# A change to a kernel

A Trainium2 kernel in raw Bass. Each change is traced through the code before it is run; then its result is given, and at the end why.

## The inputs

From the reference program:

~~~python
kernel_name = 'mk_perceiver_d1_seqx_r4_7cbc0b'
~~~

The reference program's inputs, by name, type and shape:

~~~text
x: float32 [32, 32, 256]
ctx_768: float32 [32, 257, 192]
mask_BxS2_bf1: bool [32, 257]
L0_xattn_Wq: float32 [256, 256]
L0_xattn_Wk: float32 [192, 256]
L0_xattn_Wv: float32 [192, 256]
L0_xattn_Wo: float32 [256, 256]
L0_attn_w_qkvff: float32 [1280, 256]
L0_attn_w_gated: float32 [256, 256]
L0_attn_b_gated: float32 [256]
L0_attn_w_proj: float32 [256, 256]
L0_attn_b_proj: float32 [256]
L0_attn_gn_w: float32 [256]
L0_attn_gn_b: float32 [256]
L0_attn_w_ff: float32 [256, 512]
L0_attn_rms_w: float32 [256]
L0_ffn_W1: float32 [1024, 256]
L0_ffn_b1: float32 [1024]
L0_ffn_W2: float32 [256, 1024]
L0_ffn_b2: float32 [256]
~~~

## The kernel

This version passes the check below. Parts that the changes do not touch are left out, as marked.

~~~python
from contextlib import ExitStack
import numpy as np
import concourse.bass as bass
from concourse import mybir
F32, F16, BF16, U8 = mybir.dt.float32, mybir.dt.float16, mybir.dt.bfloat16, mybir.dt.uint8
ALU = mybir.AluOpType
ACT = mybir.ActivationFunctionType
AX_X = mybir.AxisListType.X
B, S, C = 32, 32, 256
M, CC = 257, 192
H, HD = 16, 16
G, A = 4, 4
MF = 256
TB = 4
T = B // TB
P = 128
KR = CC - P
FF = 1024
BIG = 2.0 ** 126
HUGE = 3.0e38
EPS = 1e-5
SLOTS = 5
PASSED = {}
PE_PLAN = {0: [("T2", 2)], 2: [("O2", 3)], 4: [("ST", 2)], 5: [("Y", 2)], 6: [("XT", -1)], 7: [("Q", -1)],
           8: [("OT", 1)], 9: [("WO", 1), ("YT", 2)], 11: [("ACC", 2)], 12: [("T", 1)], 14: [("QK", 1)],
           15: [("G", 1)], 16: [("FF", 1), ("T3", 2)], 17: [("VR", 1)], 18: [("Ha", 2)], 19: [("Hb", 2)]}
ACT_PLAN = {6: [("y_squares", 2), ("XT", -1)], 7: [("Q", -1)], 10: [("squares_sum", 1)],
            12: [("T", 1)], 16: [("G", 1), ("T3", 2)], 17: [("VR", 1), ("FF", 1)], 18: [("Ha", 2)],
            19: [("Hb", 2)]}
DVE_PLAN = {0: [("Hb", 3), ("T2", 2)], 3: [("O2", 3), ("q_stats", -1)], 4: [("ST", 2)], 5: [("q_norm", -1), ("Y", 2)],
            6: [("y_variance", 2)], 8: [("OT", 1), ("y_norm", 2)], 9: [("WO", 1), ("YT", 2)], 10: [("norm", 1)],
            11: [("rms_norm", 1), ("ACC", 2)], 12: [("T", 1), ("ffn_norm", 2)],
            14: [("QK", 1)], 15: [("G", 1)], 16: [("T3", 2)], 17: [("gate", 1)], 19: [("Ha", 2)]}
POOL_PLAN = {0: [("low_b", 3), ("r_queries", 2)], 4: [("q_norm", -1)], 6: [("y_rstd", 2)],
             9: [("norm", 1)], 11: [("nrm", 1), ("ffn_norm", 2)], 12: [("out_bias", 2), ("residual", 1)],
             15: [("qk_sum", 1)], 17: [("gates", 1)], 18: [("v_blocks", 1)], 19: [("low_a", 2)]}
JOBS = {0: {3 + i: ("qkvff", i) for i in range(6)} | {9: ("gated", 0), 12: ("means", 0)},
        1: {0: ("w1", 0), 1: ("w1", 1), 2: ("w2", 0), 3: ("w2", 1), 4: ("wff", 0), 10: ("proj", 0)}}
ORDER = [(step, slot) for step in JOBS for slot in JOBS[step]]
JOB_COUNT = {place: number for number, place in enumerate(ORDER)}
TERNARY = {13: (0, 0), 14: (0, 1), 16: (1, 0), 17: (1, 1)}
FIRST_STEP = {15: "XT", 16: "Q"}
def job_of(t, slot, inside):
    if not inside and (t, slot) in JOB_COUNT:
        return JOB_COUNT[t, slot], *JOBS[t][slot]
    return None
def placed(t, b, later, inside):
    tile, place = t + (b + later) // TB, (b + later) % TB
    return (tile, place) if inside or 0 <= tile < T else None
def due(plan, slot, t, inside):
    first = not inside and t == 0
    if first and FIRST_STEP.get(slot) in [name for stages in plan.values() for name, _ in stages]:
        yield FIRST_STEP[slot], 1
    for name, lag in plan.get(slot, []):
        if first and name in FIRST_STEP.values():
            continue
        if inside or 0 <= t - lag < T:
            yield name, t - lag
def run_steps(engine, step):
    for t in range(3):
        step(t)
    with engine.Fori(3, T - 1) as t:
        step(t, True)
    for t in range(T - 1, T + 3):
        step(t)
def need(engine, semaphore, value):
    if isinstance(value, int) and value <= 0:
        return
    engine.wait_ge(semaphore, value)
def apart(engine, *waits):
    waits = [w for w in waits if not (isinstance(w[1], int) and w[1] <= 0)]
    for semaphore, value in waits:
        engine.wait_ge(semaphore, value)
    if any(not isinstance(value, int) for _, value in waits):
        engine.sem_inc(PASSED[engine], 1)
def block_kernel(nc, d, out, vl_dram, mask_dram):
    with ExitStack() as ctx:
        def sb(name, shape, dt=F32):
            return ctx.enter_context(nc.sbuf_tensor(name, shape, dt))
        def ps(name, shape):
            return ctx.enter_context(nc.psum_tensor(name, shape, F32))
        sems = {}
        def sem(name):
            if name not in sems:
                sems[name] = ctx.enter_context(nc.semaphore(name))
            return sems[name]
        ident = sb("ident", [P, P])
        ident16 = sb("ident16", [P, P], F16)
        ones = sb("ones", [P, P])
        halves = sb("halves", [P, 2, G * TB])
        cos_t = sb("cos_t", [P, 2 * C])
        sin_t = sb("sin_t", [P, 2 * C])
        decay = sb("decay", [P, 2, 2 * P])
        head_mask = sb("head_mask", [P, A])
        batch_mask = sb("batch_mask", [P, TB])
        wq = sb("wq", [P, 2, C])
        wkv32 = sb("wkv32", [P, 4, C])
        wkv_hi = sb("wkv_hi", [P, 4, C], F16)
        wkv_lo = sb("wkv_lo", [P, 4, C], F16)
        wo = sb("wo", [P, 2, C])
        qkvff_n = sb("qkvff_n", [P, 10, C])
        gated_n = sb("gated_n", [P, 2, C])
        proj_n = sb("proj_n", [P, 2, C])
        ff_n = sb("ff_n", [P, 2, 2 * C])
        w1_n = sb("w1_n", [P, 8, C])
        w2_n = sb("w2_n", [P, 2, FF])
        rms = sb("rms", [P, 2])
        b_gate = sb("b_gate", [P, 2])
        gn_w = sb("gn_w", [P, 2])
        gn_b = sb("gn_b", [P, 2])
        gn_w2 = sb("gn_w2", [P, 2])
        gn_b2 = sb("gn_b2", [P, 2])
        b1 = sb("b1", [P, 8])
        b_proj = sb("b_proj", [P, C])
        b2 = sb("b2", [P, C])
        qkvff_hi = sb("qkvff_hi", [P, 2, 5 * C], F16)
        qkvff_lo = sb("qkvff_lo", [P, 2, 5 * C], F16)
        gated_hi = sb("gated_hi", [P, 2, C], F16)
        gated_lo = sb("gated_lo", [P, 2, C], F16)
        wff = sb("wff", [P, 4, C])
        wproj = sb("wproj", [P, 2, C])
        w1_t = sb("w1_t", [P, 8, C], F16)
        w2_t = sb("w2_t", [P, 2, FF], F16)
        below = sb("below", [P, 2 * FF], F16)
        scratch = sb("scratch", [P, 2 * FF])
        w1 = sb("w1", [P, 2, FF], F16)
        w2 = sb("w2", [P, 8, C], F16)
        abs_sum = sb("abs_sum", [P, 2])
        mean_abs = sb("mean_abs", [P, 2])
        thr_up = sb("thr_up", [P, 2])
        thr_down = sb("thr_down", [P, 2])
        last_n = sb("last_n", [B, CC])
        last_t = sb("last_t", [P, 2, B])
        k_last = sb("k_last", [P, 2, B])
        v_last = sb("v_last", [B, C])
        vl = sb("vl", [P, B, 64])
        xq = sb("xq", [P, C])
        q_stats = sb("q_stats", [P, 6])
        q_mv = sb("q_mv", [P, 2])
        q_ve = sb("q_ve", [P, 1])
        q_rstd = sb("q_rstd", [P, 1])
        xnq = sb("xnq", [P, C])
        xq_t = sb("xq_t", [P, 2, P])
        q_t = sb("q_t", [P, 2, P])
        qbd = sb("qbd", [P, 2, TB, A, S])
        ctx_s = sb("ctx_s", [P, TB, 2, CC + KR])
        mask_u8 = sb("mask_u8", [B, M], U8)
        mask_all = sb("mask_all", [B, M], BF16)
        mask_b = sb("mask_b", [P, TB, M], BF16)
        c_hi = sb("c_hi", [P, 2, 4, P], F16)
        c_lo = sb("c_lo", [P, 2, 2, P], F16)
        k_t = sb("k_t", [P, 2, 2, M])
        v_s = sb("v_s", [P, TB, 2, G, 2, 64], F16)
        sm = sb("sm", [P, G, M])
        neg_max = sb("neg_max", [P, G])
        prob = sb("prob", [P, 2, G, M])
        sums = sb("sums", [P, TB, G])
        p_hi = sb("p_hi", [P, 2, 4, P], F16)
        p_lo = sb("p_lo", [P, 2, 4, P], F16)
        rsum = sb("rsum", [P, 2, G])
        last_pv = sb("last_pv", [P, TB, G, HD])
        o_raw = sb("o_raw", [P, 2, G, HD])
        o_sum = sb("o_sum", [P, 2, G, HD])
        o_c = sb("o_c", [P, TB, 64])
        o_t = sb("o_t", [P, 2, TB, S])
        xr = sb("xr", [P, C])
        x1 = sb("x1", [P, C])
        stats = sb("stats", [P, 6])
        mv = sb("mv", [P, 2])
        var_eps = sb("var_eps", [P, 1])
        rstd = sb("rstd", [P, 1])
        xn = sb("xn", [P, C])
        squares = sb("squares", [P, C])
        sum_sq = sb("sum_sq", [P, 1])
        nrm = sb("nrm", [P, 1])
        nrm_c = sb("nrm_c", [P, 1])
        rnrm = sb("rnrm", [P, 1])
        xu = sb("xu", [P, C])
        x_hi = sb("x_hi", [P, 4, P], F16)
        x_lo = sb("x_lo", [P, 4, P], F16)
        gate_b = sb("gate_b", [P, 2, P])
        gate_th = sb("gate_th", [P, 2, P])
        gate = sb("gate", [P, 2, P])
        gate_w = sb("gate_w", [P, 2, P])
        gate_o = sb("gate_o", [P, 2, P])
        below2 = scratch.bitcast(F16)[:, 0:2 * FF]
        qk_cos, qk_sin = scratch[:, 0:512], scratch[:, 512:1024]
        qk = scratch[:, 1024:1536].rearrange("p (k n) -> p k n", k=4)
        qk_t = scratch[:, 1536:2048].rearrange("p (k n) -> p k n", k=4)
        rbd = w2_n[:, 0, :].rearrange("p (m b a r) -> p m b a r", m=2, b=TB, a=A)
        vr = sb("vr", [P, C])
        vbd = w2_n[:, 1, :].rearrange("p (g b n) -> p g b n", g=G, b=TB)
        ff_g = sb("ff_g", [P, 4, P])
        st = sb("st", [P, 2, 2, P])
        y_sum = sb("y_sum", [P, TB * G])
        y_mean = sb("y_mean", [P, TB * G])
        y_ctr = sb("y_ctr", [P, TB * G, HD])
        y_sq = sb("y_sq", [P, TB * G, HD])
        y_ss = sb("y_ss", [P, TB * G])
        y_ve = sb("y_ve", [P, TB * G])
        y_rstd = sb("y_rstd", [P, TB * G])
        y_n = sb("y_n", [P, TB, G, HD])
        y_g = sb("y_g", [P, 2, TB, S])
        y_t = sb("y_t", [P, 2, TB, S])
        x_res = sb("x_res", [P, C])
        x_resb = sb("x_resb", [P, C])
        x2 = sb("x2", [P, C])
        f_stats = sb("f_stats", [P, 6])
        f_mv = sb("f_mv", [P, 2])
        f_ve = sb("f_ve", [P, 1])
        f_rstd = sb("f_rstd", [P, 1])
        f_xn = sb("f_xn", [P, C])
        f_hi = sb("f_hi", [P, 2, P], F16)
        f_lo = sb("f_lo", [P, 2, P], F16)
        h_g = w1_n[:, 0:4, :].rearrange("p k (i n) -> p (k i) n", i=2)
        h_hi = w1_t[:, 0:4, :].rearrange("p k (i n) -> p (k i) n", i=2)
        h_lo = w1_t[:, 4:8, :].rearrange("p k (i n) -> p (k i) n", i=2)
        x2b = sb("x2b", [P, C])
        y_out = sb("y_out", [P, C])
        p_ct = ps("p_ct", [P, 512])
        p_kv = ps("p_kv", [P, 512])
        p_s = [ps("p_s0", [P, 512]), ps("p_s1", [P, 512])]
        p_pt = ps("p_pt", [P, 512])
        p_o = ps("p_o", [P, 512])
        p_r = ps("p_r", [P, 1024])
        r0, r1 = p_r[:, 0:512], p_r[:, 512:1024]
        def ax(ap, n):
            return ap.unsqueeze(2).broadcast_to([ap.shape[0], ap.shape[1], n])
        def by_group(w, k):
            return [w[:, k, P * h + 64 * pair:P * h + 64 * pair + 64].rearrange("p (g e) -> p g e", g=G)
                    for pair in range(2) for h in range(2)]
        def load_kv_weights(engine, w, i):
            engine.dma_start(wkv32[:, i, :], d[w][0:P, :]).then_inc(sem(f"{w}_in"), 16)
            engine.dma_start(wkv32[0:64, i + 1, :], d[w][P:CC, :]).then_inc(sem(f"{w}_in"), 16)
            engine.dma_start(wkv32[64:P, i + 1, :], d[w][P:CC, :]).then_inc(sem(f"{w}_in"), 16)
        def bank_of(job):
            return r1 if job % 2 == 1 and job < 12 else r0
        def by_head(w):
            return [w.rearrange("p (g a e) -> p a g e", g=G, a=A)[:, a, :, :] for a in range(A)]
# ... lines 240 to 244 left out
            def load_context(t, b):
                n = 4 * t + b
                need(sp, sem("ct_done"), n - 3)
                src = d["ctx"][bass.ds(n, 1), 0:MF, :].rearrange("o (j p) c -> p (o j) c", p=P)
                sp.dma_start(ctx_s[:, b, :, 0:CC], src).then_inc(sem(f"ctx_in{b}"), 16)
                sp.dma_start(ctx_s[:, b, :, CC:], src[:, :, P:CC]).then_inc(sem(f"ctx_in{b}"), 16)
            def load_mask(t, b):
                n = 4 * t + b
                need(sp, sem("masked"), 4 * (n - 3))
                sp.dma_start(mask_b[:, b, :], mask_dram[bass.ds(n, 1), :].broadcast_to([P, M])
                             ).then_inc(sem(f"mask_in{b}"), 16)
            def load_xq(t):
                need(sp, sem("xnq_ready"), t)
                sp.dma_start(xq[:, :], x_rows[bass.ds(t * P, P), :]).then_inc(sem("xq_in"), 16)
# ... lines 259 to 278 left out
            def load_last_values(first, last, loaded):
                for a in range(A):
                    sp.dma_start(vl[32 * a:32 * a + 32, first:last, :],
                                 vl_dram[first:last, 64 * a:64 * a + 64].unsqueeze(0).broadcast_to([S, last - first, 64])
                                 ).then_inc(sem(loaded), 16)
# ... lines 284 to 333 left out
        def _(pe):
# ... lines 335 to 412 left out
            def heads_transposed(o, rows):
                for b in range(TB):
                    for pair in range(2):
                        half = slice(64 * pair, 64 * pair + 64)
                        last = mm(o[half, 64 * b:64 * b + 64], rows[b], ident[:, half], start=True, stop=True)
                return last
            def OT(u):
                apart(pe, (sem("oc_ready"), 2 * u + 2))
                last = heads_transposed(r1, [o_c[:, b, :] for b in range(TB)])
                last.then_inc(sem("ot_done"), 1)
            def WO(u):
                if isinstance(u, int) and u == 0:
                    pe.wait_ge(sem("wo_in"), 64)
                pe.wait_ge(sem("ot_ready"), u + 1)
                for h in range(2):
                    last = mm(r1[:, 0:C], o_t[:, h, :, :], wo[:, h, :], start=(h == 0), stop=(h == 1))
                last.then_inc(sem("wo_done"), 1)
# ... lines 430 to 438 left out
            def XT(u):
                pe.wait_ge(sem("xnq_ready"), u + 1)
                need(pe, sem("q_t_ready"), u)
                need(pe, sem("y_ctr_ready"), u - 2)
                for k in range(2):
                    last = nc.tensor.transpose(r0[:, P * k:P * k + P], xnq[:, P * k:P * k + P], ident[:, :])
                last.then_inc(sem("xt_done"), 1)
            def Q(u):
                pe.wait_ge(sem("xq_t_ready"), u + 1)
                for m in range(2):
                    for k in range(2):
                        last = mm(r0[:, P * m:P * m + P], wq[:, k, P * m:P * m + P], xq_t[:, k, :],
                                  start=(k == 0), stop=(k == 1))
                last.then_inc(sem("q_done"), 1)
            def hidden(u, bank, first):
                for m in range(4):
                    o, c = bank[:, P * m:P * m + P], slice(P * (first + m), P * (first + m) + P)
                    for k in range(2):
                        mm(o, w1[:, k, c], f_hi[:, k, :], start=(k == 0), stop=False)
                        last = mm(o, w1[:, k, c], f_lo[:, k, :], start=False, stop=(k == 1))
                last.then_inc(sem("h_done"), 1)
            def Ha(u):
                pe.wait_ge(sem("f_hi_ready"), u + 1)
                pe.wait_ge(sem("f_lo_ready"), u + 1)
                if not (isinstance(u, int) and u + 1 == T):
                    pe.wait_ge(sem("vr_ready"), u + 2)
                hidden(u, r1, 0)
            def Hb(u):
                if not (isinstance(u, int) and u + 1 == T):
                    pe.wait_ge(sem("ff_g_ready"), u + 2)
                hidden(u, r0, 4)
# ... lines 470 to 480 left out
            def three(o, cols):
                for k in range(2):
                    mm(o, x_hi[:, 2 + k, :], qkvff_hi[:, k, cols], start=(k == 0), stop=False)
                    mm(o, x_hi[:, 2 + k, :], qkvff_lo[:, k, cols], start=False, stop=False)
                    last = mm(o, x_lo[:, 2 + k, :], qkvff_hi[:, k, cols], start=False, stop=(k == 1))
                return last
            def QK(u):
                pe.wait_ge(sem("x_hi_ready"), u + 1)
                pe.wait_ge(sem("x_lo_ready"), u + 1)
                three(r1[:, :], slice(0, 2 * C)).then_inc(sem("qk_done"), 1)
# ... lines 491 to 499 left out
            def VR(u):
                pe.wait_ge(sem("qk_taken"), 3 * (u + 1))
                need(pe, sem("f_lo_ready"), u)
                three(r1[:, 0:C], slice(2 * C, 3 * C)).then_inc(sem("vr_done"), 1)
# ... lines 504 to 541 left out
            def Y(u):
# ... lines 543 to 548 left out
                last.then_inc(sem("y_done"), 1)
            def YT(u):
                more = not isinstance(u, int) or u + 3 < T
                apart(pe, (sem("y_n_ready"), u + 1), (sem("q_t_ready"), u + 4 if more else 0))
                last = heads_transposed(r0, [y_n[:, b, :, :] for b in range(TB)])
                last.then_inc(sem("yt_done"), 1)
            def ACC(u):
                pe.wait_ge(sem("y_t_ready"), u + 1)
                for e in range(4):
# ... lines 558 to 561 left out
            def weights(job, name, part):
# ... lines 563 to 613 left out
                last.then_inc(sem("job_done"), 1)
            stages = {"OT": OT, "WO": WO, "T3": T3, "XT": XT, "Q": Q, "T": TR, "G": GA, "QK": QK, "VR": VR, "Ha": Ha, "Hb": Hb,
                      "O2": O2, "FF": FFN, "T2": T2, "ST": ST, "Y": Y, "YT": YT, "ACC": ACC}
            pe.wait_ge(sem("ident_in"), 16)
            context_transposed(0, 0)
# ... lines 619 to 667 left out
        def _(act):
            def copy(o, i):
                return nc.scalar.activation(o, i, ACT.Copy)
            def context_high(t, b):
                n, par = 4 * t + b, b % 2
                act.wait_ge(sem("ct_done"), n + 1)
                need(act, sem("v_done"), n - 1)
                copy(c_hi[:, par, :, :], p_ct[:, :].rearrange("p (j n) -> p j n", j=4)).then_inc(sem("hi_done"), 1)
            def keys_out(t, b):
                n, par = 4 * t + b, b % 2
                act.wait_ge(sem("k_done"), n + 1)
                need(act, sem("s_done"), 4 * (n - 1))
                copy(k_t[:, par, :, 0:MF], p_kv[:, :].rearrange("p (m n) -> p m n", m=2)).then_inc(sem("kt_ready"), 1)
            def exps(t, b, g):
                n, par = 4 * t + b, b % 2
                act.wait_ge(sem("masked"), 4 * n + g + 1)
                if g == 0:
                    need(act, sem("pt_done"), 2 * (n - 1))
                    need(act, sem("last_pv_ready"), n - 1)
                    if par == 0:
                        need(act, sem("rsum_ready"), 2 * t + b // 2 - 1)
                nc.scalar.activation(prob[:, par, g, :], sm[:, g, :], ACT.Exp, bias=neg_max[:, g:g + 1], scale=-1.0,
                                     accum_out=sums[:, b, g:g + 1]).then_inc(sem("exp_done"), 1)
            def probs_high(t, b, pair):
                n = 4 * t + b
                act.wait_ge(sem("pt_done"), 2 * n + 1 + pair)
                need(act, sem("pv_done"), 2 * n - 1 + pair)
                copy(p_hi[:, pair, :, :], p_pt[:, :].rearrange("p (j n) -> p j n", j=4)
                     ).then_inc(sem(f"p_hi{pair}_ready"), 1)
            def values_high(t, b):
                n = 4 * t + b
                act.wait_ge(sem("v_done"), n + 1)
                need(act, sem("pv_done"), 2 * (n - 3))
                copy(v_s[:, b, :, :, 0, :], p_kv[:, :].rearrange("p (j g n) -> p j g n", j=2, g=G)
                     ).then_inc(sem("v_hi_ready"), 1)
            def XT(u):
                act.wait_ge(sem("xt_done"), u + 1)
                need(act, sem("q_done"), u)
                copy(xq_t[:, :, :], r0[:, 0:C].rearrange("p (k n) -> p k n", k=2)).then_inc(sem("xq_t_ready"), 1)
            def Q(u):
                act.wait_ge(sem("q_done"), u + 1)
                need(act, sem("qbd_ready"), 4 * u)
                copy(q_t[:, :, :], r0[:, 0:C].rearrange("p (k n) -> p k n", k=2)).then_inc(sem("q_t_ready"), 1)
            def T3(u):
                act.wait_ge(sem("t3_done"), u + 1)
                need(act, sem("h_done"), 2 * u)
                copy(f_hi[:, :, :], r1[:, 0:C].rearrange("p (k n) -> p k n", k=2)).then_inc(sem("f_hi_ready"), 1)
            def hidden(u, bank, first):
                act.wait_ge(sem("h_done"), 2 * u + 1 + first // 4)
                for m in range(4):
                    nc.scalar.activation(h_g[:, first + m, :], bank[:, P * m:P * m + P], ACT.Gelu,
                                         bias=b1[:, first + m:first + m + 1]).then_inc(sem("h_g_ready"), 1)
            def Ha(u):
                need(act, sem("h_lo_ready"), 2 * u)
                hidden(u, r1, 0)
            def Hb(u):
                hidden(u, r0, 4)
            def squares_sum(u):
                act.wait_ge(sem("xn_ready"), u + 1)
                need(act, sem("nrm_ready"), u)
                nc.scalar.activation(squares[:, :], xn[:, :], ACT.Square,
                                     accum_out=sum_sq[:, :]).then_inc(sem("ss_ready"), 1)
            def TR(u):
                act.wait_ge(sem("tr_done"), u + 1)
                need(act, sem("ff_done"), u)
                copy(x_hi[:, :, :], r0[:, :].rearrange("p (k n) -> p k n", k=4)).then_inc(sem("x_hi_ready"), 1)
            def GA(u):
                act.wait_ge(sem("gate_b_ready"), u + 1)
                need(act, sem("gate_ready"), u)
                nc.scalar.activation(gate_th[:, :, :], gate_b[:, :, :], ACT.Tanh,
                                     scale=0.5).then_inc(sem("gate_th_ready"), 1)
            def VR(u):
                act.wait_ge(sem("vr_done"), u + 1)
                need(act, sem("vbd_ready"), u)
                copy(vr[:, :], r1[:, 0:C]).then_inc(sem("vr_ready"), 1)
            def FFN(u):
                act.wait_ge(sem("ff_done"), u + 1)
                need(act, sem("acc_done"), u)
                nc.scalar.activation(ff_g[:, :, :], r0[:, :].rearrange("p (k n) -> p k n", k=4),
                                     ACT.Gelu).then_inc(sem("ff_g_ready"), 1)
            def y_squares(u):
                act.wait_ge(sem("y_ctr_ready"), u + 1)
                need(act, sem("y_ss_ready"), u)
                nc.scalar.activation(y_sq[:, :, :], y_ctr[:, :, :], ACT.Square).then_inc(sem("y_sq_ready"), 1)
# ... lines 752 to 822 left out
        def _(dve):
# ... lines 824 to 833 left out
            def values_low(t, b):
                n = 4 * t + b
                dve.wait_ge(sem("v_hi_ready"), n + 1)
                need(dve, sem("pv_done"), 2 * (n - 3))
                v.tensor_tensor(v_s[:, b, :, :, 1, :], p_kv[:, :].rearrange("p (j g n) -> p j g n", j=2, g=G),
                                v_s[:, b, :, :, 0, :], ALU.subtract).then_inc(sem("v_lo_ready"), 1)
            def mask_scores(t, b, g):
                n, par, half = 4 * t + b, b % 2, g % 2
                apart(dve, (sem("s_done"), 4 * n + g + 1), (sem(f"mask_in{b}"), 16 * (t + 1)),
                      (sem("exp_done"), 4 * (n - 1) + g + 1))
                v.tensor_tensor_reduce(sm[:, g, :], p_s[half][:, 0:M], mask_b[:, b, :], -(HD ** -0.5), HUGE,
                                       ALU.add, ALU.min, neg_max[:, g:g + 1]).then_inc(sem("masked"), 1)
            def probs_low(t, b, pair):
                n = 4 * t + b
                dve.wait_ge(sem(f"p_hi{pair}_ready"), n + 1)
                need(dve, sem("pv_done"), 2 * n - 1 + pair)
                v.tensor_tensor(p_lo[:, pair, :, :], p_pt[:, :].rearrange("p (j n) -> p j n", j=4),
                                p_hi[:, pair, :, :], ALU.subtract).then_inc(sem(f"p_lo{pair}_ready"), 1)
# ... lines 852 to 855 left out
                    need(dve, sem("oc_ready"), 2 * t + b // 2)
                    v.reciprocal(rsum[:, :, :], sums[:, b - 1:b + 1, :]).then_inc(sem("rsum_ready"), 1)
                dve.wait_ge(sem("pv_done"), 2 * n + 2)
                need(dve, sem("o_summed"), 2 * t + b // 2)
# ... lines 860 to 863 left out
            def statistics(u, x, st_, mv_, stats_sem, mv_sem, used_sem):
                need(dve, used_sem, u)
                v.bn_stats(st_[:, :], x[:, :]).then_inc(stats_sem, 1)
                apart(dve, (stats_sem, u + 1))
                v.bn_aggr(mv_[:, :], st_[:, :]).then_inc(mv_sem, 1)
            def q_stats_(u):
                dve.wait_ge(sem("xq_in"), 16 * (u + 1))
                statistics(u, xq, q_stats, q_mv, sem("q_stats_ready"), sem("q_mv_ready"), sem("xnq_ready"))
            def q_norm(u):
                dve.wait_ge(sem("q_rstd_ready"), u + 1)
                need(dve, sem("xt_done"), u)
                v.tensor_scalar(xnq[:, :], xq[:, :], q_mv[:, 0:1], q_rstd[:, 0:1], ALU.subtract, ALU.mult
                                ).then_inc(sem("xnq_ready"), 1)
            def OT(u):
                dve.wait_ge(sem("ot_done"), u + 1)
                need(dve, sem("wo_done"), u)
                v.tensor_copy(o_t[:, :, :, :], r1[:, 0:C].rearrange("p (b h r) -> p h b r", b=TB, h=2)
                              ).then_inc(sem("ot_ready"), 1)
            def WO(u):
                dve.wait_ge(sem("wo_done"), u + 1)
                dve.wait_ge(sem("xr_in"), 16 * (u + 1))
# ... lines 885 to 888 left out
            def T3(u):
                dve.wait_ge(sem("f_hi_ready"), u + 1)
                need(dve, sem("h_done"), 2 * u)
                v.tensor_tensor(f_lo[:, :, :], r1[:, 0:C].rearrange("p (k n) -> p k n", k=2), f_hi[:, :, :],
                                ALU.subtract).then_inc(sem("f_lo_ready"), 1)
            def norm(u):
                dve.wait_ge(sem("rstd_ready"), u + 1)
                need(dve, sem("tr_done"), u)
                need(dve, sem("xres_ready"), 2 * u)
                v.tensor_scalar(xn[:, :], x1[:, :], mv[:, 0:1], rstd[:, 0:1], ALU.subtract, ALU.mult
                                ).then_inc(sem("xn_ready"), 1)
# ... lines 900 to 907 left out
            def high_hidden(u, half):
                dve.wait_ge(sem("h_g_ready"), 8 * u + 4 * half + 4)
                if half == 0:
                    need(dve, sem("o2_done"), u)
                part = slice(4 * half, 4 * half + 4)
                v.tensor_copy(h_hi[:, part, :], h_g[:, part, :]).then_inc(sem("h_hi_ready"), 1)
            def Ha(u):
                high_hidden(u, 0)
            def Hb(u):
                high_hidden(u, 1)
            def TR(u):
                dve.wait_ge(sem("x_hi_ready"), u + 1)
                need(dve, sem("ff_done"), u)
                v.tensor_tensor(x_lo[:, :, :], r0[:, :].rearrange("p (k n) -> p k n", k=4), x_hi[:, :, :],
                                ALU.subtract).then_inc(sem("x_lo_ready"), 1)
            def T2(u):
                dve.wait_ge(sem("t2_done"), u + 1)
                need(dve, sem("st_done"), u)
                need(dve, sem("rbd_ready"), u)
                v.tensor_copy(qk_t[:, :, :], r1[:, :].rearrange("p (k n) -> p k n", k=4)).then_inc(sem("qk_t_ready"), 1)
            def GA(u):
                dve.wait_ge(sem("g_done"), u + 1)
                need(dve, sem("gate_ready"), u)
                v.tensor_tensor(gate_b[:, :, :], r0[:, 0:C].rearrange("p (h n) -> p h n", h=2), ax(b_gate[:, :], P),
                                ALU.add).then_inc(sem("gate_b_ready"), 1)
            def QK(u):
                dve.wait_ge(sem("qk_done"), u + 1)
                need(dve, sem("qk_ready"), u)
                v.tensor_tensor(qk_cos[:, :], r1[:, :], cos_t[:, :], ALU.mult).then_inc(sem("qk_taken"), 1)
                v.tensor_tensor(qk_sin[:, 0::2], r1[:, 1::2], sin_t[:, 0::2], ALU.mult).then_inc(sem("qk_taken"), 1)
                v.tensor_tensor(qk_sin[:, 1::2], r1[:, 0::2], sin_t[:, 1::2], ALU.mult).then_inc(sem("qk_taken"), 1)
            def gate_out(u):
                dve.wait_ge(sem("gate_th_ready"), u + 1)
                need(dve, sem("gate_w_ready"), u)
                need(dve, sem("gate_o_ready"), u)
                v.scalar_tensor_tensor(out=gate[:, :, :], in0=gate_th[:, :, :], scalar=1.0, in1=gate_b[:, :, :],
                                       op0=ALU.add, op1=ALU.mult).then_inc(sem("gate_ready"), 1)
            def O2(u):
                dve.wait_ge(sem("o2_done"), u + 1)
                dve.wait_ge(sem("x2b_ready"), u + 1)
                dve.wait_ge(sem("out_free"), 16 * (u + 1))
                v.tensor_tensor(y_out[:, :], r1[:, 0:C], x2b[:, :], ALU.add).then_inc(sem("y_ready"), 1)
            def ST(u):
                dve.wait_ge(sem("st_done"), u + 1)
                need(dve, sem("y_done"), u)
                for half in range(2):
                    v.tensor_tensor(st[:, half, :, :].rearrange("p m n -> p (m n)"),
                                    p_r[:, 512 * half:512 * half + 256], decay[:, half, :], ALU.mult
                                    ).then_inc(sem("st_ready"), 1)
            def Y(u):
                dve.wait_ge(sem("y_done"), u + 1)
                grouped = r0[:, 0:C].rearrange("p (i n) -> p i n", n=HD)
                v.tensor_reduce(y_sum[:, :], grouped, AX_X, ALU.add).then_inc(sem("y_sum_ready"), 1)
                dve.wait_ge(sem("y_sum_ready"), u + 1)
                v.tensor_scalar(y_mean[:, :], y_sum[:, :], 1.0 / HD, None, ALU.mult).then_inc(sem("y_mean_ready"), 1)
                dve.wait_ge(sem("y_mean_ready"), u + 1)
                need(dve, sem("y_sq_ready"), u)
                v.tensor_tensor(y_ctr[:, :, :], grouped, ax(y_mean[:, :], HD), ALU.subtract
                                ).then_inc(sem("y_ctr_ready"), 1)
            def y_variance(u):
                dve.wait_ge(sem("y_sq_ready"), u + 1)
                need(dve, sem("y_ve_ready"), u)
                v.tensor_reduce(y_ss[:, :], y_sq[:, :, :], AX_X, ALU.add).then_inc(sem("y_ss_ready"), 1)
            def y_norm(u):
                dve.wait_ge(sem("y_rstd_ready"), u + 1)
                need(dve, sem("yt_done"), u)
                v.tensor_tensor(y_n[:, :, :, :].rearrange("p b g n -> p g b n"),
                                y_ctr[:, :, :].rearrange("p (g b) n -> p g b n", g=G),
                                y_rstd[:, :].rearrange("p (g b) -> p g b", g=G).unsqueeze(3).broadcast_to([P, G, TB, HD]),
                                ALU.mult
                                ).then_inc(sem("y_n_ready"), 1)
            def YT(u):
                dve.wait_ge(sem("yt_done"), u + 1)
                dve.wait_ge(sem("gate_w_ready"), u + 1)
                need(dve, sem("acc_done"), u)
                v.tensor_tensor(y_g[:, :, :, :], r0[:, 0:C].rearrange("p (b h r) -> p h b r", b=TB, h=2),
                                gate_w[:, :, :].rearrange("p h (b r) -> p h b r", b=TB), ALU.mult
                                ).then_inc(sem("y_g_ready"), 1)
                dve.wait_ge(sem("y_g_ready"), u + 1)
                dve.wait_ge(sem("gate_o_ready"), u + 1)
                v.tensor_tensor(y_t[:, :, :, :].rearrange("p h b r -> p h (b r)"),
                                y_g[:, :, :, :].rearrange("p h b r -> p h (b r)"), gate_o[:, :, :], ALU.add
                                ).then_inc(sem("y_t_ready"), 1)
            def ACC(u):
                dve.wait_ge(sem("acc_done"), u + 1)
                dve.wait_ge(sem("xres_ready"), 2 * (u + 1))
                need(dve, sem("x2b_ready"), u)
                v.tensor_tensor(x2[:, :], r0[:, 0:C], x_resb[:, :], ALU.add).then_inc(sem("x2_ready"), 1)
                dve.wait_ge(sem("x2_ready"), u + 1)
                statistics(u, x2, f_stats, f_mv, sem("f_stats_ready"), sem("f_mv_ready"), sem("f_xn_ready"))
            def ffn_norm(u):
                dve.wait_ge(sem("f_rstd_ready"), u + 1)
                need(dve, sem("t3_done"), u)
                v.tensor_scalar(f_xn[:, :], x2[:, :], f_mv[:, 0:1], f_rstd[:, 0:1], ALU.subtract, ALU.mult
                                ).then_inc(sem("f_xn_ready"), 1)
            def ternary(i, half):
                w, tern, n = ((w1_n, w1_t, 4), (w2_n, w2_t, 1))[i]
                blocks = slice(n * half, n * half + n)
                cols = slice(FF * half, FF * half + FF)
                flat = w[:, blocks, :].rearrange("p k n -> p (k n)")
                if i == 0:
                    v.tensor_scalar(below[:, cols], flat, thr_down[:, 0:1], None, ALU.is_lt
                                    ).then_inc(sem("below_ready"), 1)
                    dve.wait_ge(sem("below_ready"), half + 1)
                else:
                    dve.wait_ge(sem("below2_ready"), half + 1)
                v.scalar_tensor_tensor(out=tern[:, blocks, :].rearrange("p k n -> p (k n)"), in0=flat,
                                       scalar=thr_up[:, i:i + 1], in1=(below if i == 0 else below2)[:, cols], op0=ALU.is_gt,
                                       op1=ALU.subtract).then_inc(sem("ternary_ready"), 1)
            def weights(job, name, part):
                bank = bank_of(job)
                dve.wait_ge(sem("job_done"), job + 1)
                dve.wait_ge(sem("job_hi"), job + 1)
                if name == "qkvff":
                    k, lot = part // 3, part % 3
                    w = 512 if lot < 2 else 256
                    cols = slice(512 * lot, 512 * lot + w)
                    last = v.scalar_tensor_tensor(out=qkvff_lo[:, k, cols], in0=bank[:, 0:w], scalar=rms[:, k:k + 1],
                                                  in1=qkvff_hi[:, k, cols], op0=ALU.mult, op1=ALU.subtract)
                elif name == "gated":
                    for k in range(2):
                        for o, i, hi in zip(by_group(gated_lo, k), by_head(bank[:, 256 * k:256 * k + 256]),
                                            by_group(gated_hi, k)):
                            last = v.tensor_tensor(o, i, hi, ALU.subtract)
                elif name == "wff":
                    last = v.tensor_copy(wff[:, 2:4, :], r1[:, :].rearrange("p (k n) -> p k n", k=2))
                elif name == "proj":
                    last = v.tensor_copy(wproj[:, 1, :], bank[:, C:2 * C])
                elif name == "w1":
                    last = v.tensor_copy(w1[:, part, 512:1024], bank.bitcast(F16)[:, 512:1024])
                elif name == "w2":
                    last = v.tensor_copy(w2[:, 4 * part + 2:4 * part + 4, :],
                                         bank.bitcast(F16)[:, 512:1024].rearrange("p (k n) -> p k n", k=2))
                else:
                    v.tensor_scalar(mean_abs[:, :], bank[:, 0:2], 1.0 / (FF * C), 1e-8, ALU.mult, ALU.max
                                    ).then_inc(sem("mean_abs_ready"), 1)
                    dve.wait_ge(sem("mean_abs_ready"), 1)
                    v.tensor_scalar(thr_up[:, :], mean_abs[:, :], 0.5, None, ALU.mult).then_inc(sem("thr_ready"), 1)
                    v.tensor_scalar(thr_down[:, :], mean_abs[:, :], -0.5, None, ALU.mult).then_inc(sem("thr_ready"), 1)
                    dve.wait_ge(sem("thr_ready"), 2)
                    dve.sem_inc(sem("job_lo"), 1)
                    return
                last.then_inc(sem("job_lo"), 1)
            context_low(0, 0)
            dve.wait_ge(sem("last_tr"), 1)
            v.tensor_copy(last_t[:, 0, :], r0[:, 0:B]).then_inc(sem("last_t_ready"), 1)
            v.tensor_copy(last_t[0:64, 1, :], r0[0:64, B:2 * B]).then_inc(sem("last_t_ready"), 1)
            dve.wait_ge(sem("wkv_split"), 1)
            v.tensor_tensor(wkv_lo[:, :, :], wkv32[:, :, :], wkv_hi[:, :, :], ALU.subtract
                            ).then_inc(sem("wkv_split"), 1)
            q_stats_(0)
            q_norm(0)
            dve.wait_ge(sem("last_kv"), 1)
            for a in range(A):
                last = v.tensor_copy(v_last[:, 64 * a:64 * a + 64].rearrange("p (g n) -> p g n", g=G),
                                     r1[0:B, 256:512].rearrange("p (g a n) -> p a g n", g=G, a=A)[:, a, :, :])
            last.then_inc(sem("v_last_ready"), 1)
            values_low(0, 0)
            context_low(0, 1)
            v.tensor_copy(ident16[:, :], ident[:, :]).then_inc(sem("ident16_ready"), 1)
            stages = {"OT": OT, "WO": WO, "T3": T3, "norm": norm, "rms_norm": rms_norm, "Ha": Ha, "Hb": Hb, "T": TR, "T2": T2, "G": GA,
                      "QK": QK, "gate": gate_out, "O2": O2, "q_stats": q_stats_, "q_norm": q_norm, "ST": ST, "Y": Y,
                      "y_variance": y_variance, "y_norm": y_norm, "YT": YT, "ACC": ACC, "ffn_norm": ffn_norm}
            def step(t, inside=False):
                for slot in range(TB * SLOTS):
                    b, part = slot // SLOTS, slot % SLOTS
                    now, before, before2, next1, next2 = (placed(t, b, k, inside) for k in (0, -1, -2, 1, 2))
                    if part == 0 and now:
                        mask_scores(t, b, 0)
                        mask_scores(t, b, 1)
                    if part == 1 and before:
                        probs_low(*before, 0)
                    if part == 2 and now:
                        mask_scores(t, b, 2)
                        mask_scores(t, b, 3)
                    if part == 2 and before2:
                        output_taken(*before2)
                    if part == 3 and before:
                        probs_low(*before, 1)
                    if part == 4 and next1:
                        values_low(*next1)
                    if part == 4 and next2:
                        context_low(*next2)
                    if job_of(t, slot, inside):
                        weights(*job_of(t, slot, inside))
                    if not inside and t == 0 and slot in TERNARY:
                        ternary(*TERNARY[slot])
                    for name, u in due(DVE_PLAN, slot, t, inside):
                        stages[name](u)
            run_steps(dve, step)
        @blk.gpsimd
        def _(pool):
            PASSED[pool] = sem("pool_passed")
            g_ = nc.gpsimd
            def rstd_of(u, mv_, ve, rs, mv_sem, used_sem, ve_sem, rs_sem):
                apart(pool, (mv_sem, u + 1), (used_sem, u))
                g_.tensor_scalar(ve[:, :], mv_[:, 1:2], EPS, None, ALU.add).then_inc(ve_sem, 1)
                pool.wait_ge(ve_sem, u + 1)
                g_.tensor_tensor(rs[:, :], ve[:, :], halves[:, 0, 0:1], ALU.pow).then_inc(rs_sem, 1)
            def last_key(t, b):
                n, par = 4 * t + b, b % 2
                need(pool, sem("s_done"), 4 * (n - 1))
                g_.tensor_copy(k_t[:, par, :, MF:M], k_last[:, :, bass.ds(n, 1)]).then_inc(sem("klast_ready"), 1)
            def last_value(t, b):
                n, par = 4 * t + b, b % 2
                pool.wait_ge(sem("exp_done"), 4 * n + 4)
                need(pool, sem("o_summed"), 2 * t + b // 2 - 1)
                g_.tensor_tensor(last_pv[:, b, :, :], vl[:, bass.ds(n, 1), :].rearrange("p o (g n) -> p (o g) n", g=G),
                                 prob[:, par, :, MF:M].broadcast_to([P, G, HD]), ALU.mult
                                 ).then_inc(sem("last_pv_ready"), 1)
            def output_scaled(t, b):
                pair = 2 * t + b // 2
                pool.wait_ge(sem("rsum_ready"), pair + 1)
                pool.wait_ge(sem("o_taken"), 4 * (4 * t + b + 1))
                need(pool, sem("oc_ready"), pair)
                g_.tensor_tensor(o_sum[:, :, :, :], o_raw[:, :, :, :], last_pv[:, b - 1:b + 1, :, :], ALU.add
                                 ).then_inc(sem("o_summed"), 1)
                pool.wait_ge(sem("o_summed"), pair + 1)
                need(pool, sem("ot_done"), t)
                g_.tensor_tensor(o_c[:, b - 1:b + 1, :].rearrange("p b (g n) -> p (b g) n", g=G),
                                 o_sum[:, :, :, :].rearrange("p b g n -> p (b g) n"),
                                 ax(rsum[:, :, :].rearrange("p b g -> p (b g)"), HD), ALU.mult
                                 ).then_inc(sem("oc_ready"), 1)
            def queries(u, b):
                n = 4 * u + b
                if b == 0:
                    pool.wait_ge(sem("q_t_ready"), u + 1)
                need(pool, sem("s_done"), 4 * (n - 4) + 4)
                g_.tensor_tensor(qbd[:, :, b, :, :],
                                 q_t[:, :, S * b:S * b + S].unsqueeze(2).broadcast_to([P, 2, A, S]),
                                 head_mask[:, :].unsqueeze(1).unsqueeze(3).broadcast_to([P, 2, A, S]), ALU.mult
                                 ).then_inc(sem("qbd_ready"), 1)
            def norm(u):
                rstd_of(u, mv, var_eps, rstd, sem("mv_ready"), sem("xn_ready"), sem("var_eps_ready"), sem("rstd_ready"))
            def nrm_(u):
                pool.wait_ge(sem("ss_ready"), u + 1)
                need(pool, sem("nrm_c_ready"), u)
                g_.tensor_tensor(nrm[:, :], sum_sq[:, :], halves[:, 1, 0:1], ALU.pow).then_inc(sem("nrm_ready"), 1)
            def low_hidden(u, half):
                pool.wait_ge(sem("h_hi_ready"), 2 * u + half + 1)
                if half == 0:
                    need(pool, sem("o2_done"), u)
                part = slice(4 * half, 4 * half + 4)
                g_.tensor_tensor(h_lo[:, part, :], h_g[:, part, :], h_hi[:, part, :], ALU.subtract
                                 ).then_inc(sem("h_lo_ready"), 1)
            def low_a(u):
                low_hidden(u, 0)
            def low_b(u):
                low_hidden(u, 1)
            def ternary_below(half):
                if half == 0:
                    pool.wait_ge(sem("thr_ready"), 2)
                g_.tensor_scalar(below2[:, FF * half:FF * half + FF], w2_n[:, half, :], thr_down[:, 1:2],
                                 None, ALU.is_lt).then_inc(sem("below2_ready"), 1)
            def q_norm(u):
                rstd_of(u, q_mv, q_ve, q_rstd, sem("q_mv_ready"), sem("xnq_ready"), sem("q_ve_ready"), sem("q_rstd_ready"))
            def residual(u):
                pool.wait_ge(sem("xn_ready"), u + 1)
                need(pool, sem("x2_ready"), u)
                g_.tensor_tensor(x_res[:, :], x1[:, :], xn[:, :], ALU.add).then_inc(sem("xres_ready"), 1)
                pool.wait_ge(sem("xres_ready"), 2 * u + 1)
                g_.tensor_tensor(x_resb[:, :], x_res[:, :], b_proj[:, :], ALU.add).then_inc(sem("xres_ready"), 1)
            def qk_sum(u):
                pool.wait_ge(sem("qk_taken"), 3 * (u + 1))
                need(pool, sem("t2_done"), u)
                g_.tensor_tensor(qk[:, :, :].rearrange("p k n -> p (k n)"), qk_cos[:, :], qk_sin[:, :], ALU.add
                                 ).then_inc(sem("qk_ready"), 1)
            def v_blocks(u):
                pool.wait_ge(sem("vr_ready"), u + 1)
                need(pool, sem("y_done"), u)
                g_.tensor_tensor(vbd[:, :, :, :],
                                 vr[:, :].rearrange("p (g n) -> p g n", g=G).unsqueeze(2).broadcast_to([P, G, TB, 64]),
                                 batch_mask[:, :].unsqueeze(1).unsqueeze(3).broadcast_to([P, G, TB, 64]), ALU.mult
                                 ).then_inc(sem("vbd_ready"), 1)
            def gates(u):
                pool.wait_ge(sem("gate_ready"), u + 1)
                need(pool, sem("y_t_ready"), u)
                g_.tensor_tensor(gate_w[:, :, :], gate[:, :, :], ax(gn_w2[:, :], P), ALU.mult
                                 ).then_inc(sem("gate_w_ready"), 1)
                g_.tensor_tensor(gate_o[:, :, :], gate[:, :, :], ax(gn_b2[:, :], P), ALU.mult
                                 ).then_inc(sem("gate_o_ready"), 1)
            def r_queries(u):
                pool.wait_ge(sem("qk_t_ready"), u + 1)
                need(pool, sem("st_done"), u)
                for m in range(2):
                    last = g_.tensor_tensor(
                        rbd[:, m, :, :, :],
                        qk_t[:, m, :].rearrange("p (b r) -> p b r", b=TB).unsqueeze(2).broadcast_to([P, TB, A, S]),
                        head_mask[:, :].unsqueeze(1).unsqueeze(3).broadcast_to([P, TB, A, S]), ALU.mult)
                last.then_inc(sem("rbd_ready"), 1)
            def y_rstd_(u):
                apart(pool, (sem("y_ss_ready"), u + 1), (sem("y_n_ready"), u))
                g_.tensor_scalar(y_ve[:, :], y_ss[:, :], 1.0 / HD, EPS, ALU.mult, ALU.add).then_inc(sem("y_ve_ready"), 1)
                pool.wait_ge(sem("y_ve_ready"), u + 1)
                g_.tensor_tensor(y_rstd[:, :], y_ve[:, :], halves[:, 0, :], ALU.pow).then_inc(sem("y_rstd_ready"), 1)
            def ffn_norm(u):
                rstd_of(u, f_mv, f_ve, f_rstd, sem("f_mv_ready"), sem("f_xn_ready"), sem("f_ve_ready"), sem("f_rstd_ready"))
            def out_bias(u):
                pool.wait_ge(sem("x2_ready"), u + 1)
                need(pool, sem("y_ready"), u)
                g_.tensor_tensor(x2b[:, :], x2[:, :], b2[:, :], ALU.add).then_inc(sem("x2b_ready"), 1)
            g_.memset(halves[:, 0, :], -0.5).then_inc(sem("halves_ready"), 1)
            g_.memset(halves[:, 1, :], 0.5).then_inc(sem("halves_ready"), 1)
            g_.memset(ones[:, :], 1.0).then_inc(sem("ones_ready"), 1)
            pool.wait_ge(sem("halves_ready"), 2)
            pool.wait_ge(sem("mask_u8_in"), 16)
            g_.tensor_scalar(mask_all[:, :], mask_u8[:, :], 1.0, BIG, ALU.subtract, ALU.mult
                             ).then_inc(sem("mask_ready"), 1)
            q_norm(0)
            pool.wait_ge(sem("k_last_ready"), 1)
            last_key(0, 0)
            pool.wait_ge(sem("masks_in"), 32)
            for b in range(TB):
                queries(0, b)
            stages = {"norm": norm, "nrm": nrm_, "low_a": low_a, "low_b": low_b, "q_norm": q_norm, "residual": residual,
                      "qk_sum": qk_sum, "v_blocks": v_blocks, "gates": gates, "r_queries": r_queries,
                      "y_rstd": y_rstd_, "ffn_norm": ffn_norm, "out_bias": out_bias}
            queries_at = {9: [0, 1], 13: [2], 18: [3]}
            def step(t, inside=False):
                for slot in range(TB * SLOTS):
                    b, part = slot // SLOTS, slot % SLOTS
                    before, next1 = placed(t, b, -1, inside), placed(t, b, 1, inside)
                    pair = placed(t, b, -2, inside) if b % 2 == 1 else None
                    if part == 1 and before:
                        if not inside and before in ((0, 0), (1, 0)):
                            pool.wait_ge(sem("vl_in" if t == 0 else "vl_rest_in"), 64)
                        last_value(*before)
                    if part == 2 and pair:
                        output_scaled(*pair)
                    if part == 2 and next1:
                        last_key(*next1)
                    if inside or t + 1 < T:
                        first = not inside and t == 0
                        for place in (range(TB) if slot == 18 else []) if first else queries_at.get(slot, []):
                            queries(t + 1, place)
                    if not inside and t == 0 and slot == 15:
                        pool.wait_ge(sem("vec_in"), 16 * 3 * A)
                        g_.tensor_scalar(gn_w2[:, :], gn_w[:, :], 0.5, None, ALU.mult).then_inc(sem("gn_ready"), 1)
                        g_.tensor_scalar(gn_b2[:, :], gn_b[:, :], 0.5, None, ALU.mult).then_inc(sem("gn_ready"), 1)
                        pool.wait_ge(sem("gn_ready"), 2)
                    if not inside and t == 0 and slot in (14, 15):
                        ternary_below(slot - 14)
                    for name, u in due(POOL_PLAN, slot, t, inside):
                        stages[name](u)
            run_steps(pool, step)
def tables():
    f = np.float32
    p = np.arange(P)
    t = {"ident": np.eye(P, dtype=f)}
    t["head_mask"] = ((p[:, None] % 64) // HD == np.arange(A)[None, :]).astype(f)
    t["batch_mask"] = (p[:, None] // S == np.arange(TB)[None, :]).astype(f)
    half = C // 2
    pos = np.arange(S, dtype=f)
    angle = pos[:, None] * (f(1.0) / f(10000.0) ** (np.arange(half, dtype=f) / f(half)))[None, :]
    base = (np.arange(0, C, 2, dtype=f) + f(0.4 * C)) / f(1.4 * C)
    scale = base[None, :] ** ((pos - f(S // 2)) / f(128))[:, None]
    cos = np.repeat(np.concatenate([np.cos(angle) * scale, np.cos(angle) / scale], 1), 2, axis=1)
    sin = np.repeat(np.concatenate([np.sin(angle) * scale, np.sin(angle) / scale], 1), 2, axis=1)
    sin = sin * np.tile(np.array([-1.0, 1.0], f), C)[None, :]
    t["cos_t"] = np.tile(cos, (TB, 1)).astype(f)
    t["sin_t"] = np.tile(sin, (TB, 1)).astype(f)
    gamma = f(1.0) - f(2.0) ** (f(-5.0) - np.arange(H, dtype=f))
    diff = np.arange(S)[None, :] - np.arange(S)[:, None]
    by_head = np.where(diff[None] >= 0, gamma[:, None, None] ** np.maximum(diff, 0)[None].astype(f), 0) * HD ** -0.5
    by_head = by_head.reshape(2, 2, A, S, S).transpose(3, 1, 0, 2, 4).reshape(S, 2 * 2 * A * S)
    t["decay"] = np.tile(by_head, (TB, 1)).astype(f)
    return t
def kernel(**inputs):
    import concourse.bacc as bacc
    from concourse.bass_utils import run_bass_kernel_spmd as run
    nc = bacc.Bacc("TRN2", target_bir_lowering=False, num_devices=1)
    names = {"x": "x", "ctx": "ctx_768", "mask": "mask_BxS2_bf1", "wq": "L0_xattn_Wq", "wk": "L0_xattn_Wk",
             "wv": "L0_xattn_Wv", "wo": "L0_xattn_Wo", "qkvff": "L0_attn_w_qkvff", "gated": "L0_attn_w_gated",
             "b_gate": "L0_attn_b_gated", "proj": "L0_attn_w_proj", "b_proj": "L0_attn_b_proj",
             "gn_w": "L0_attn_gn_w", "gn_b": "L0_attn_gn_b", "wff": "L0_attn_w_ff", "rms": "L0_attn_rms_w",
             "w1": "L0_ffn_W1", "b1": "L0_ffn_b1", "w2": "L0_ffn_W2", "b2": "L0_ffn_b2"}
    host = {k: np.ascontiguousarray(inputs[v]) for k, v in names.items()}
    host["x"] = host["x"].reshape(B * S, C)
    host["mask"] = host["mask"].view(np.uint8)
    host.update(tables())
    arrays, d = {}, {}
    for k, a in host.items():
        arrays[f"in_{k}"] = a
        d[k] = nc.dram_tensor(f"in_{k}", a.shape, mybir.dt.from_np(a.dtype), kind="ExternalInput").ap()
    out = nc.dram_tensor("out", (B * S, C), F32, kind="ExternalOutput").ap()
    vl_dram = nc.dram_tensor("vl_dram", (B, C), F32, kind="Internal").ap()
    mask_dram = nc.dram_tensor("mask_dram", (B, M), BF16, kind="Internal").ap()
    block_kernel(nc, d, out, vl_dram, mask_dram)
    r = run(nc, [arrays], core_ids=[0])
    return r.results[0]["out"].reshape(B, S, C)
~~~

## The check

Each version is built for the chip and then run in the instruction-level simulator with its race detector on. The run must end, and the outputs must be finite and agree with the reference within bounds. A version can fail by a data race, a semaphore race, a deadlock, NaN or inf, wrong values, a read of memory that it has not written, or a refusal by the build. The simulator fills memory that was never written with NaN and refuses most reads of bytes that still belong to an earlier tile.

## Change 1, to the kernel above

~~~diff
--- before.py
+++ after.py
@@ -22,16 +22,16 @@
 SLOTS = 5
 PASSED = {}
 PE_PLAN = {0: [("T2", 2)], 2: [("O2", 3)], 4: [("ST", 2)], 5: [("Y", 2)], 6: [("XT", -1)], 7: [("Q", -1)],
-           8: [("OT", 1)], 9: [("WO", 1), ("YT", 2)], 11: [("ACC", 2)], 12: [("T", 1)], 14: [("QK", 1)],
+           8: [("OT", 1)], 9: [("WO", 1)], 10: [("YT", 2)], 11: [("ACC", 2)], 12: [("T", 1)], 14: [("QK", 1)],
            15: [("G", 1)], 16: [("FF", 1), ("T3", 2)], 17: [("VR", 1)], 18: [("Ha", 2)], 19: [("Hb", 2)]}
 ACT_PLAN = {6: [("y_squares", 2), ("XT", -1)], 7: [("Q", -1)], 10: [("squares_sum", 1)],
             12: [("T", 1)], 16: [("G", 1), ("T3", 2)], 17: [("VR", 1), ("FF", 1)], 18: [("Ha", 2)],
             19: [("Hb", 2)]}
 DVE_PLAN = {0: [("Hb", 3), ("T2", 2)], 3: [("O2", 3), ("q_stats", -1)], 4: [("ST", 2)], 5: [("q_norm", -1), ("Y", 2)],
-            6: [("y_variance", 2)], 8: [("OT", 1), ("y_norm", 2)], 9: [("WO", 1), ("YT", 2)], 10: [("norm", 1)],
+            6: [("y_variance", 2)], 8: [("OT", 1)], 9: [("WO", 1), ("y_norm", 2)], 10: [("norm", 1), ("YT", 2)],
             11: [("rms_norm", 1), ("ACC", 2)], 12: [("T", 1), ("ffn_norm", 2)],
             14: [("QK", 1)], 15: [("G", 1)], 16: [("T3", 2)], 17: [("gate", 1)], 19: [("Ha", 2)]}
-POOL_PLAN = {0: [("low_b", 3), ("r_queries", 2)], 4: [("q_norm", -1)], 6: [("y_rstd", 2)],
+POOL_PLAN = {0: [("low_b", 3), ("r_queries", 2)], 4: [("q_norm", -1)], 7: [("y_rstd", 2)],
              9: [("norm", 1)], 11: [("nrm", 1), ("ffn_norm", 2)], 12: [("out_bias", 2), ("residual", 1)],
              15: [("qk_sum", 1)], 17: [("gates", 1)], 18: [("v_blocks", 1)], 19: [("low_a", 2)]}
 JOBS = {0: {3 + i: ("qkvff", i) for i in range(6)} | {9: ("gated", 0), 12: ("means", 0)},
~~~

### Trace

1. Hunk lines:
- PE_PLAN: YT (lag 2) moves from slot 9, after WO, to slot 10 alone. It writes bank r0, reads y_n and increments yt_done.
- DVE_PLAN: y_norm moves from slot 8 (after OT) to slot 9 (after WO); YT moves from slot 9 to slot 10 after norm. They touch y_n, y_ctr, y_rstd, y_g, y_t, r0.
- POOL_PLAN: y_rstd moves from slot 6 to slot 7. It touches y_ss, y_ve, y_rstd.
No body, shape or semaphore value changes.

2. Trips. With T = 8, run_steps unrolls t = 0..2, loops t = 3..6, and unrolls 7..10. Lag 2 makes these stages run for t = 2..9, u = 0..7, on all three engines. Each still runs once per u, and the `apart` calls run equally often.

3. Does a job collide with PE YT at slot 10? JOBS has `10: ("proj", 0)` at t = 1, job 13; `job < 12` fails, so it uses r0. At t = 1, u = -1 and YT is skipped. No job exists at t = 2. There is no meeting.

4. Is r0 free when PE YT writes it? It waits `(sem("y_n_ready"), u + 1), (sem("q_t_ready"), u + 4 if more else 0)`. At t = 2, u = 0: y_n_ready 1 and q_t_ready 4. Q(3) ran at slot 7 of t = 2, and ACT's copy out of r0 is its fourth increment, so that read has ended. The DVE reads in Y(0) precede y_n through y_ctr, y_sq, y_ss and y_rstd. In the loop's last trip t = 6, u = 4: q_t_ready 8 is Q(7), which exists. At t = 7, u = 5: 8 < 8 is false, and no Q(8) runs. Between slots 7 and 10 the plan has only OT and WO, both on r1.

5. Can ACC overwrite r0 before DVE has read YT's result? PE ACC at slot 11 begins `pe.wait_ge(sem("y_t_ready"), u + 1)`, and y_t_ready follows the y_g multiply that reads r0 through `dve.wait_ge(sem("y_g_ready"), u + 1)`. Part of ACC's body is left out, but this wait is printed. The PSUM page of the Trainium skill says two engines in one bank and quadrant collide; the waits separate them here. DVE's WO reads r1 and YT writes r0, which is another bank.

6. Does PE YT overwrite data that DVE still reads, or DVE overwrite y_n under PE? y_norm(u) has `need(dve, sem("yt_done"), u)`: for u = 1 at t = 3 it needs yt_done 1, from slot 10 of t = 2. y_g and y_t are guarded by `need(dve, sem("acc_done"), u)`. Gates: `gate_w_ready` u + 1 came from Pool slot 17 of step u + 1, a step earlier; the next gates call waits `y_t_ready`. All hold with the later slot.

7. Pool y_rstd at slot 7 now stands behind output_scaled and last_key. For t = 2, output_scaled works on (1, 3): it wants rsum_ready 4 and o_taken 32, from output_taken at DVE slot 7 (partly left out). last_key(2, 2) wants s_done 36, the scores of (2, 1), which DVE's mask_scores at slot 7 also consumes. DVE slots up to 7 need no y_rstd, since y_norm is now at 9. So Pool is not held by a consumer of its own result. y_ss_ready comes from DVE slot 6.

8. Is there a ring around slots 8 to 10? DVE OT (8) waits ot_done; PE OT waits oc_ready from Pool slot 7, ahead of y_rstd. DVE WO (9) waits wo_done from PE slot 9, which no longer has YT behind it. DVE y_norm waits Pool slot 7. PE YT (10) waits DVE slot 9. Pool norm (9) waits mv from DVE WO, placed before y_norm; DVE norm (10) waits Pool's rstd; ACT squares_sum waits xn. DVE YT waits PE slot 10.

9. DVE's slot 10 also starts with mask_scores(t, 2, 0) and (t, 2, 1). Their s_done may come from PE before or after YT in slot 10; the PE step is left out. Either way PE YT asks only for DVE slot 9, so no edge returns to DVE slot 10.

10. Same-engine reads: the VectorE page warns that program order does not make a read after a write safe. y_norm reads y_ctr through the Y, ACT, DVE, Pool chain ending in `dve.wait_ge(sem("y_rstd_ready"), u + 1)`. YT's second operation waits y_g_ready. norm and YT share no buffer.

11. Tail, t = 9, u = 7: y_variance 6, y_rstd 7, y_norm 9, YT 10, ACC 11; norm and WO are absent. The order stands. y_ve is next waited on by y_variance a step later through `y_ve_ready`, u, already posted.

12. Weighing: no fault is found; the moves keep producer before consumer on every engine. The riskiest access is PE YT's write to r0 at slot 10, closed by the `apart` line and, behind it, ACC's y_t_ready wait. The forecast is that the version will pass; the remaining doubt is the PE step that is left out.

Verdict before the run: it passes the check (chance of passing: 94 in 100).

### Result

The version failed with a data race.

~~~text
RaceCondition: Single-core race (core 0)
READ(last_pv) without proper synchronization with prior op WRITE(last_pv) which is Pool instruction #274, but this READ is only synchronized with Pool instructions through #273.
Prior Instruction I-5931 :  PL TensorTensor wait:S[o_summed]>=14 out=[dt.float32@last_pv_set+192:[[256, 128], [1, 64]]] in=[dt.float32@vl_set+1984:[[2048, 128], [1, 64]], dt.float32@prob_set+1284:[[2056, 128], [257, 4], [0, 16]]] op=AluOpType.mult  update:S[last_pv_ready]++1
Current Instruction I-5935 :  PL TensorTensor wait:S[oc_ready]>=15 out=[dt.float32@o_sum_set:[[128, 128], [1, 128]]] in=[dt.float32@o_raw_set:[[128, 128], [1, 128]], dt.float32@last_pv_set+128:[[256, 128], [1, 128]]] op=AluOpType.add  update:S[o_summed]++1
~~~

## Trying a fix

Both instructions are on Pool. The write, through `o_summed` 14, `last_pv` +192 and `vl` +1984, is `last_value(7, 3)` at slot 1 of step 8. The read, after `oc_ready` 15, is `output_scaled(7, 3)` at slot 7, taking `last_pv` from +128. It waits for `rsum_ready`, `o_taken` and `oc_ready`, never `last_pv_ready`. Before the change, `y_rstd` at slot 6 waited for Pool's own `y_ve_ready`, which covered the earlier write. The POOL_PLAN line moved that behind the read. In earlier steps `last_key`, issued between write and read, likely orders them through PE's scores; in step 8 neither it nor `q_norm` runs. The repair must supply completion of the `last_pv` write. A wait in `output_scaled` serves every pair and keeps all moves.

~~~diff
--- before.py
+++ after.py
@@ -1118,4 +1118,5 @@
             def output_scaled(t, b):
                 pair = 2 * t + b // 2
+                pool.wait_ge(sem("last_pv_ready"), 4 * t + b + 1)
                 pool.wait_ge(sem("rsum_ready"), pair + 1)
                 pool.wait_ge(sem("o_taken"), 4 * (4 * t + b + 1))
~~~

For pair (7, 3) the new wait asks for `last_pv_ready` 32, which the thirty-second `last_value` posts, so the read follows both halves it uses. No ring can form: the awaited call always stands earlier on Pool. In other pairs one later increment may already be issued, but it comes from the same engine after the counted ones, as with ACT's wait in `exps`. What remains is a second fault in steps 8 to 10 that the first one hid. Chance of passing: 88 in 100.

The patched version passed the check.

The run confirms that ordering the read after `last_pv_ready` clears the reported race, and no second fault showed; the patched version was not run on a chip. The patch cures the reported race and keeps every move of change 1. It waits in every pair, though the message names pair 15; where other waits already give this order, it adds none. The account of `last_key` ordering earlier steps is a guess at left-out PE lines, marked likely. For the reads at slot 7 of steps 1 to 6 it is not needed: `q_norm` at slot 4 waits for Pool's own `q_ve_ready`, which covers the write at slot 1. Only step 7, where `q_norm` has dropped out, leans on it.

## Why change 1 failed

The deciding rule comes from the message: for the checker, Pool program order alone does not order a Pool write and a later Pool read. A wait on a Pool compute instruction issued after the write covers it, as the wording "synchronized with Pool instructions through" shows. Before the change, `pool.wait_ge(sem("y_ve_ready"), u + 1)` in `y_rstd(6)` protected the pair in this way.

On a chip, both instructions cover 128 partitions from partition 0, so each Q7 core reads what it wrote. The GPSIMD page's stale-read hazard needs a different core, so likely only the checker objects. Not run.

The trace in hindsight. Step 7 failed. It noted that "Pool y_rstd at slot 7 now stands behind output_scaled and last_key" but tested only whether Pool could block. It did not ask which earlier Pool write the wait at slot 6 had covered. Step 10, "Same-engine reads", took up only DVE pairs. Step 12's "producer before consumer on every engine" then treated Pool issue order as enough.

The printed code showed the gap: before its read of `last_pv`, `output_scaled` waits for `rsum_ready`, `o_taken` and `oc_ready` alone, and the only printed wait on `last_pv_ready`, in `exps`, asks for n - 1. For n = 31 that is 30, while the last write makes it 32, the count for which the patched version waits.

Step 7 also miscounted: `last_key(2, 2)` waits `s_done` 36, which ends with the scores of (2, 0), not (2, 1). DVE's slot 7 masks (2, 1), so that sentence is wrong too; the finding of no deadlock is unaffected. Step 11 walked the tail only at t = 9, not at the failing trip t = 8; and as u = 7 is the last, no `y_variance` follows a step later there.

To carry over. When a stage containing a wait on its own engine's instruction moves past another stage of that engine, list the engine's earlier writes that the wait covered, and check that each reader now ahead of it still has a wait on that write's semaphore or on something ordered after the write, or an explicit drain between the write and the read. Include the tail trips, where other stages that wait have dropped out.
